# A change to a kernel

A Trainium2 kernel in raw Bass. Each change is traced through the code before it is run; then its result is given, and at the end why.

## The inputs

From the reference program:

~~~python
kernel_name = 'mk_hybrid_d2_jaxref_r8_4ea434'
~~~

The reference program's inputs, by name, type and shape:

~~~text
L0_attn_a_x: float32 [2, 1024, 128]
L0_attn_a_qkv_w: float32 [384, 128]
L0_attn_a_qkv_b: float32 [384]
L0_attn_a_out_w: float32 [128, 128]
L0_attn_a_out_b: float32 [128]
L0_attn_b_W_in: float32 [256, 128]
L0_attn_b_b_in: float32 [256]
L0_attn_b_W_s: float32 [128, 128]
L0_attn_b_b_s: float32 [128]
L0_attn_b_W_o: float32 [128, 128]
L0_attn_b_b_o: float32 [128]
L0_ffn_w_gate: int32 [384, 128]
L0_ffn_w_up: int32 [384, 128]
L0_ffn_w_down: int32 [128, 384]
L1_attn_a_W_q: float32 [128, 128]
L1_attn_a_W_k: float32 [128, 128]
L1_attn_a_W_v: float32 [128, 128]
L1_attn_a_W_o: float32 [128, 128]
L1_attn_a_W_down_kv: float32 [128, 32]
L1_attn_a_W_up_k: float32 [32, 128]
L1_attn_a_W_up_v: float32 [32, 128]
L1_attn_b_in_proj_w: float32 [560, 128]
L1_attn_b_conv_w: float32 [128, 1, 4]
L1_attn_b_conv_b: float32 [128]
L1_attn_b_out_proj_w: float32 [128, 144]
L1_attn_b_ln_g: float32 [128]
L1_attn_b_ln_b: float32 [128]
L1_attn_b_gn_g: float32 [128]
L1_attn_b_gn_b: float32 [128]
L1_attn_b_A_log: float32 [128, 16]
L1_attn_b_D: float32 [128]
L1_ffn_w1_w: float32 [512, 128]
L1_ffn_w1_s: float32 [512]
L1_ffn_w2_w: float32 [512, 128]
L1_ffn_w2_s: float32 [512]
L1_ffn_h1_w: float32 [512, 512]
L1_ffn_h1_s: float32 [512]
L1_ffn_h2_w: float32 [512, 512]
L1_ffn_h2_s: float32 [512]
L1_ffn_w3_w: float32 [128, 512]
L1_ffn_w3_s: float32 [128]
~~~

## The kernel

This version passes the check below. Parts that the changes do not touch are left out, as marked.

~~~python
from contextlib import ExitStack
import numpy as np
import concourse.bass as bass
from concourse import mybir
F32 = mybir.dt.float32
BF16 = mybir.dt.bfloat16
I32 = mybir.dt.int32
U8 = mybir.dt.uint8
ALU = mybir.AluOpType
ACT = mybir.ActivationFunctionType
AX_X = mybir.AxisListType.X
P = 128
B, S = 2, 1024
TOK = B * S
CH = 512
NCH = TOK // CH
H, HD = 16, 8
GH = 4
# ... lines 19 to 24 stand in the diff
HID0, HID1 = 384, 512
NJ0, NJ1 = HID0 // P, HID1 // P
QSCALE = 1.0 / 127.0
DS, KW = 16, 4
NKT = S // P
LAMBDA = 0.01
KP = 48
MROWS = 2
NGRP = B * NG
NEG = -1.0e30
def win_start(t):
    return min(max(QT * t - WIN, 0), CH - P)
def win_queries(t):
    return QT * t, min(QT * (t + 1), CH)
def shape_constants():
    p = np.arange(P)
    f = np.float32
    same = lambda w: (p[:, None] // w == p[None, :] // w).astype(f)
# ... lines 43 to 56 stand in the diff
        for a in range(NG):
# ... lines 58 to 64 stand in the diff
        ok = np.abs(win_start(t) + p[:, None] - np.arange(q0, q1)[None, :]) <= WIN
        m[:, q0:q1][ok] = 1
    c["window"] = m
    oh = np.zeros((P, DS // 4, 32), f)
    for i in range(DS // 4):
        oh[:, i, i] = 1.0 / P
    c["statecol"] = oh.reshape(P, -1)
    tri = np.zeros((P, 2 * DS), f)
# ... lines 73 to 76 left out
    for half in range(2):
# ... lines 78 to 88 left out
def build(nc, W, out):
    ctx = ExitStack()
    with ctx:
        def sb(name, shape, dt=F32):
            return ctx.enter_context(nc.sbuf_tensor(name, shape, dt))
        sems = {}
        def sem(name):
            if name not in sems:
                sems[name] = ctx.enter_context(nc.semaphore(name))
            return sems[name]
        PS = ctx.enter_context(nc.psum_tensor("PS", [P, 8, CH], F32))
        XP = sb("XP", [P, TOK])
        XR = sb("XR", [P, TOK])
        XN = sb("XN", [P, TOK])
        SQ = sb("SQ", [P, NCH, CH])
        loads = []
        ARENA = 124 * 1024
# ... lines 106 to 112 stand in the diff
            else:
                t = sb("w_" + name, [P, width], dt)
            loads.append((t, name))
            return t
        center, mean, ident = load("center", P), load("mean", P), load("ident", P)
        N_FIRST = len(loads)
# ... lines 119 to 129 stand in the diff
        wsT, bs_ = load("wsT", P), load("bs", 1)
        woT, bo_ = load("woT", P), load("bob", 1)
        N_EARLY = len(loads)
        w1T, w2T = load("w1T", HID1), load("w2T", HID1)
        h1T, h2T = load("h1T", NJ1 * HID1), load("h2T", NJ1 * HID1)
        w3T = load("w3T", HID1)
        scl = load("scl", 4 * NJ1 + 1)
        wqkv1, wlow = load("wqkv1", 3 * P), load("wlow", 3 * P)
        wo1 = load("wo1", NG * P)
        fixT = load("fixT", GH * P)
        minT = load("minT", 6 * P)
# ... lines 141 to 151 stand in the diff
            if at is None:
                at = arena_at[0]
                arena_at[0] += size
            assert at + size <= ARENA, (at, size)
            v = arena[:, at:at + size].bitcast(dt)
            if len(free) == 2:
                v = v.rearrange("p (a b) -> p a b", a=free[0])
            if len(free) == 3:
                v = v.rearrange("p (a b c) -> p a b c", a=free[0], b=free[1])
            if len(free) == 4:
                v = v.rearrange("p (a b c d) -> p a b c d", a=free[0], b=free[1], c=free[2])
            return v
        def chunk(c, n=CH):
            return bass.ts(c, n)
# ... lines 166 to 169 left out
        x_ready = sem("x_ready")
        x_in, w_first, w_a0, w_in, w_late = (sem(n) for n in ("x_in", "w_first", "w_a0", "w_in", "w_late"))
        consts_ready, ffn0_ready = sem("consts_ready"), sem("ffn0_ready")
        load_parts = ((w_first, 0, N_FIRST), (w_a0, N_FIRST, N_A0), (w_in, N_A0, N_EARLY), (w_late, N_EARLY, len(loads)))
        def wait_loads(eng, part):
            s, n0, n1 = load_parts[part]
            eng.wait_ge(s, 16 * (n1 - n0))
        def apart(eng):
# ... lines 178 to 184 stand in the diff
        ln_affine, ln_free = sem("ln_affine"), sem("ln_free")
        minus_half = sb("minus_half", [P, 2 * NW])
        VAR = sb("VAR", [P, 2, 2, 2 * NW])
        def spread_column(t, out_, column):
            return t.transpose(out_, column.broadcast_to((P, P)), ident[:])
        def ln_count(k, c):
            return 1 + NCH * k + c + 1
        def ln_at(bank):
            return NW * (bank % 2)
        def ln_pe(t, k, stage, src=None):
            src = src if src is not None else XP if stage < 2 else XR
            for c, bank in enumerate(LN_BANKS[k]):
                if src is XN:
                    t.wait_ge(ln_free, ln_count(k - 1, c))
                elif stage > 0:
                    t.wait_ge(x_ready, 2 + NCH * (stage - 1) + (c // 2 * 2 + 1 if stage == 2 else c))
# ... lines 201 to 209 left out
            for c, bank in enumerate(LN_BANKS[k]):
                t.wait_ge(ln_inverse, 2 * k + c // 2 + 1)
                for w in range(NW):
                    at = ln_at(bank) + w
                    mm = spread_column(t, PS[:, bank, w * P:(w + 1) * P], VAR[:, 1, c // 2, at:at + 1])
                mm.then_inc(ln_spread, 1)
        def ln_act(a, k, dst=None):
            for c, bank in enumerate(LN_BANKS[k]):
                a.wait_ge(ln_centered, NCH * k + c + 1)
                nc.scalar.activation(SQ[:, c, :], PS[:, bank, :], ACT.Square).then_inc(ln_squared, 1)
        def ln_pool(g, k):
            for half in range(2):
                g.wait_ge(ln_moved, 2 * k + half + 1)
                if half == 1:
                    g.wait_ge(ln_inverse, 2 * k + 1)
                nc.gpsimd.tensor_tensor(VAR[:, 1, half, :], VAR[:, 0, half, :], minus_half[:], ALU.pow
                                        ).then_inc(ln_inverse, 1)
        def ln_dve(v, k, dst=None, affine=None):
            dst = XN if dst is None else dst
            def move(half):
                v.wait_ge(ln_var, NCH * k + 2 * half + 2)
                b0 = min(LN_BANKS[k][2 * half:2 * half + 2])
                v.tensor_scalar(VAR[:, 0, half, :].rearrange("p (b w) -> p b w", b=2), PS[:, b0:b0 + 2, 0:NW], EPS, None,
                                ALU.add).then_inc(ln_moved, 1)
# ... lines 234 to 239 left out
            for c, bank in enumerate(LN_BANKS[k]):
# ... lines 241 to 243 left out
                if affine is None:
                    v.tensor_tensor(d, d, PS[:, bank, :], ALU.mult).then_inc(ln_free, 1)
                else:
                    v.scalar_tensor_tensor(out=d, in0=d, scalar=affine[0], in1=PS[:, bank, :],
                                           op0=ALU.mult, op1=ALU.mult).then_inc(ln_affine, 1)
                    v.wait_ge(ln_affine, c + 1)
                    v.tensor_scalar(d, d, affine[1], None, ALU.add).then_inc(ln_free, 1)
        RSUM = sb("RSUM", [P, 1, P])
        def sums_pe(t, bank, src, done):
            for a in range(NG):
                for w in range(NW):
                    mm = t.matmul(PS[32 * w:32 * w + 32, bank, 0:P], pick[:, 32 * a:32 * a + 32], src(a)[:, w * P:(w + 1) * P],
                                  start=(a == 0), stop=(a == NG - 1), skip_group_check=True)
            mm.then_inc(done, 1)
        def spread_sums_pe(t, bank, a, rsum, done):
            for w in range(NW):
                for g in range(GH):
                    row = 32 * w + GH * a + g
                    mm = t.matmul(PS[32 * g:32 * g + 32, bank, w * P:(w + 1) * P],
                                  ident[:, row:row + 1].broadcast_to((P, 32)), rsum, start=True, stop=True,
# ... lines 264 to 494 stand in the diff
        def f0_pe(t, use, k):
            def up(c, j):
                t.wait_ge(ln_free, ln_count(k, 0) + c)
                for b in range(NJ0):
                    m = NJ0 * NCH * use + NJ0 * c + b
                    r = (NJ0 * j + b) % 2
                    t.wait_ge(f0_h_free, m + 1)
# ... lines 502 to 505 left out
            def down(c, j):
                t.wait_ge(f0_h_free, 2 + NJ0 * NCH * use + NJ0 * c + NJ0)
                if j == 0:
                    t.wait_ge(ln_free, ln_count(k, NCH - 1))
                stage = (1, 3)[use]
                t.wait_ge(x_ready, 1 + NCH * stage + c)
# ... lines 512 to 520 left out
        def f0_act(a, use):
            def body(c, j):
                for b in range(NJ0):
# ... lines 524 to 526 left out
                    a.wait_ge(f0_h_free, m + 1)
                    nc.scalar.activation(F0_SG[:, r, :], PS[:, r, :], ACT.Silu).then_inc(f0_silu, 1)
            pairs(a, body)
        def f0_dve(v, use, natural):
            def up(c, j):
                for b in range(NJ0):
# ... lines 533 to 535 left out
                    v.tensor_tensor(F0_H[:, j, b, :], F0_SG[:, r, :], PS[:, 2 + r, :], ALU.mult).then_inc(f0_h_free, 1)
            def down(c, j):
                v.wait_ge(f0_y, NCH * use + c + 1)
                if natural:
                    dst = XR[:, bass.ds((c - j) * CH, S)].rearrange("p (a two) -> p a two", two=2)[:, :, j]
                    v.tensor_tensor(dst, PS[:, 4, :], XP[:, chunk(c)], ALU.add).then_inc(x_ready, 1)
                else:
                    v.tensor_tensor(XR[:, chunk(c)], PS[:, 4, :], XR[:, chunk(c)], ALU.add).then_inc(x_ready, 1)
# ... lines 544 to 548 left out
        arena_at[0] = 0
        XV, GT, SV, SA = (place([NCH, CH]) for _ in range(4))
        assert arena_at[0] <= PK_AT
        arena_at[0] = PK_AT + PK_SIZE
        SBB, HS, XS = (place([NCH, CH]) for _ in range(3))
        b0_gv, b0_gate, b0_val, b0_s, b0_sv = sem("b0_gv"), sem("b0_gate"), sem("b0_val"), sem("b0_s"), sem("b0_sv")
        b0_a, b0_b, b0_h, b0_y, b0_t = sem("b0_a"), sem("b0_b"), sem("b0_h"), sem("b0_y"), sem("b0_t")
        def b0_pe(t, k):
            for c in range(NCH + 3):
                if c < NCH:
                    t.wait_ge(ln_free, ln_count(k, c if c < 2 else NCH - 1))
# ... lines 560 to 568 left out
        def b0_act(a):
            for c in range(NCH + 1):
                if c < NCH:
                    a.wait_ge(b0_gv, c + 1)
                    nc.scalar.activation(GT[:, c, :], PS[:, 2 * c, :], ACT.Sigmoid, bias=bin_[:, 0:1]).then_inc(b0_gate, 1)
                if c >= 1:
                    a.wait_ge(b0_s, c)
                    nc.scalar.activation(SV[:, c - 1, :], PS[:, 2 * c - 1, :], ACT.Tanh, bias=bs_[:, 0:1]).then_inc(b0_sv, 1)
        def b0_dve(v):
            def scan(c):
                v.wait_ge(b0_gate, c + 1)
                v.tensor_scalar(SA[:, c, :], GT[:, c, :], -1.0, 1.0, ALU.mult, ALU.add).then_inc(b0_a, 1)
                v.wait_ge(b0_sv, c + 1)
                v.tensor_tensor(SBB[:, c, :], GT[:, c, :], SV[:, c, :], ALU.mult).then_inc(b0_b, 1)
# ... lines 583 to 588 left out
            def residual(c):
                x = slice(c * CH, (c + 1) * CH)
                v.wait_ge(b0_y, c + 1)
                v.scalar_tensor_tensor(out=XS[:, c, :], in0=PS[:, c, :], scalar=bo_[:, 0:1], in1=XN[:, x],
                                       op0=ALU.add, op1=ALU.add).then_inc(b0_t, 1)
                v.wait_ge(b0_t, c + 1)
                v.tensor_tensor(XR[:, x], XR[:, x], XS[:, c, :], ALU.add).then_inc(x_ready, 1)
# ... lines 596 to 603 left out
        arena_at[0] = 0
# ... lines 605 to 607 left out
        PK = place([NSLOT, 2, 4, S], BF16)
# ... lines 609 to 611 left out
        arena_at[0] = 0
# ... lines 613 to 722 left out
        def a1_minus_ones(g):
            g.wait_ge(x_ready, 1 + NCH)
            g.wait_ge(ln_inverse, 2 * 2)
            for i, r in enumerate((32, 96)):
                rows = PK[r:r + KP + MROWS - 32, :, 1, :, :].rearrange("p n a t -> p n (a t)")
# ... lines 728 to 789 left out
        def unit_dve(v, u):
# ... lines 791 to 793 left out
            at = S - P - q * P
# ... lines 795 to 806 left out
        def maxima_dve(v, m):
# ... lines 808 to 810 left out
            rows = slice(0, 2 * NT1)
# ... lines 812 to 861 left out
        def pv_pe(t, T):
# ... lines 863 to 869 left out
            for m, (a_, b_, q) in enumerate(layout(T)[3]):
                for g in range(GH):
                    mm = t.matmul(PS[32 * g:32 * g + 32, O_BANK, q:q + b_ - a_], VG[:, n % 2, kt, g, :],
                                  PT[:, T % 2, g, a_:b_], start=(s % NKT == 0 and m == 0), stop=(s % NKT == NKT - 1),
                                  skip_group_check=True)
            mm.then_inc(pv_free, 1)
        def exp_act(a, T, i):
            e = GH * T + i
            a0_, a1_ = layout(T)[1]
# ... lines 879 to 881 left out
        def diag_exp_act(a, T):
            at = layout(T)[2]
# ... lines 884 to 916 left out
        def last_norm_dve(v, c):
            v.wait_ge(a1_bc, c - 1)
            v.tensor_tensor(output(c, LAST), output(c, LAST), PS[:, A1_SPREAD[c], :], ALU.mult).then_inc(a1_inv, 1)
        def a1_residual_dve(v, c):
            v.wait_ge(a1_y, c + 1)
            x = XR[:, c * CH:(c + 1) * CH]
            v.tensor_tensor(x, PS[:, A1_OUT[c], :], x, ALU.add).then_inc(x_ready, 1)
# ... lines 924 to 929 left out
        def a1_pe(t):
# ... lines 931 to 940 left out
            for T in range(NSTEP):
# ... lines 942 to 976 left out
                if T == LN5_AT:
                    t.wait_ge(x_ready, 1 + NCH * 4 + 2)
# ... lines 979 to 1004 left out
                    half_out(a, n - 1, 1)
                if is_diag(T):
                    diag_exp_act(a, T)
            half_out(a, NGRP - 1, 1)
        def a1_dve(v):
# ... lines 1010 to 1016 stand in the diff
                    both_sides_dve(v, 0)
                if u == NT1 + 1:
                    maxima_dve(v, 0)
            for T in range(NSTEP):
                n, s = divmod(T, NS)
# ... lines 1022 to 1032 left out
                if s == RECIPROCAL_AT and n > 0:
                    v.wait_ge(den_in, 16 * n)
                    v.reciprocal(RS, RS).then_inc(den_r, 1)
# ... lines 1036 to 1052 left out
        def a1_sp(sp):
            sp.wait_ge(x_ready, 1 + NCH * 4)
# ... lines 1055 to 1062 left out
            def packs(n):
                for g in (1, 0, 3, 2):
                    for side, orders in ((0, ((0, 3, 0), (1, 2, 3), (2, 1, 5))), (2, ((None, 3, 0), (None, 2, 3), (None, 1, 5)))):
                        for piece, reps, at in orders:
                            rows = slice(row0(g) + at * HD, row0(g) + (at + reps) * HD)
# ... lines 1068 to 1074 left out
            def maxima(n):
                sp.wait_ge(m_l, n + 1)
                for half in range(2):
                    for k in range(2):
                        row = 64 * half + KP + k
                        dst = PK[row:row + 1, n % NSLOT, 0, :, :].rearrange("p a (t q) -> p (a t) q", q=P)
                        sp.dma_start(dst, MH[NT1 * half:NT1 * half + NT1, n % 2, k, :]).then_inc(pk_m, 16)
            def denominators(n):
                sp.wait_ge(o_free, 2 * n + 2)
                for g in range(GH):
                    sp.dma_start(dscr[n, g:g + 1, :], ON[32 * g + HD:32 * g + HD + 1, n, :]).then_inc(den_out, 16)
# ... lines 1086 to 1089 left out
            def reciprocals(n):
# ... lines 1091 to 1095 left out
                for g in range(GH):
                    sp.dma_start(RB[32 * g:32 * g + HD, :], rscr[n, g:g + 1, :].broadcast_to((HD, S))).then_inc(rec_in, 16)
# ... lines 1098 to 1123 left out
        arena_at[0] = 0
# ... lines 1125 to 1164 left out
        def spread_pe(t, pos, b, bank):
            t.wait_ge(ln_inverse, 10 + pos + 1)
            for j in range(2):
                for w in range(NW):
                    at = NW * j + w
# ... lines 1170 to 1187 left out
        def scale_dve(v, pos, b, bank, dst, affine=None):
# ... lines 1189 to 1199 left out
        def f1_pe(t, p, k0, k1):
            b = p % 2
            for k in range(k0, k1):
# ... lines 1203 to 1216 left out
                elif k < 40:
                    q, half = divmod(k - 8, 2)
# ... lines 1219 to 1229 left out
                else:
                    j, half = divmod(k - 40, 2)
# ... lines 1232 to 1238 left out
        def f1_act(a, p, k0, k1):
            for k in range(k0, k1):
                if k < 8:
# ... lines 1242 to 1245 left out
                    nc.scalar.activation(F1_SG[:, r, :], PS[:, 2 * r, :], ACT.Silu,
                                         scale=scl[:, S_W1 + blk:S_W1 + blk + 1]).then_inc(f1_silu, 1)
                elif k < 40 and k % 2 == 1:
# ... lines 1249 to 1252 left out
                    nc.scalar.activation(F1_H[F1_OUT[layer][j]][:, blk, :], PS[:, blk, :], ACT.Gelu,
                                         scale=scl[:, s0 + blk:s0 + blk + 1]).then_inc(f1_g, 1)
# ... lines 1255 to 1305 left out
        def m_evict_dve(v, c, bank0):
            j, at = c % 2, chunk(c)
# ... lines 1308 to 1737 left out
        PRELOADS = ((a1_lo_free, 8), (a1_v, 1))
        out_done = sem("out_done")
        preload = sem("preload")
        block = ctx.enter_context(nc.Block())
        @block.sync
        def _(sp):
            sp.dma_start(XP[:], W["xT"]).then_inc(x_in, 16)
            for done, n0, n1 in load_parts:
                for t, name in loads[n0:n1]:
                    sp.dma_start(t if name in early_at else t[:], W[name]).then_inc(done, 16)
            a1_sp(sp)
            for c in range(NCH):
                sp.wait_ge(x_f1, NCH + c + 1)
                sp.dma_start(out[:, chunk(c)], XR[:, chunk(c)]).then_inc(out_done, 16)
            sp.wait_ge(out_done, 16 * NCH)
        @block.tensor
        def _(t):
            t.wait_ge(x_in, 16)
# ... lines 1756 to 1762 stand in the diff
            f0_pe(t, 0, 1)
            ln_pe(t, 2, 2)
            wait_loads(t, 2)
            b0_pe(t, 2)
            ln_pe(t, 3, 3)
# ... lines 1768 to 1772 left out
        def _(a):
# ... lines 1774 to 1781 left out
            b0_act(a)
            ln_act(a, 3)
            f0_act(a, 1)
            ln_act(a, 4)
            a1_act(a)
# ... lines 1787 to 1802 stand in the diff
            v.tensor_scalar(ffn0[:], ffn0i, QSCALE, None, ALU.mult).then_inc(ffn0_ready, 1)
            a0_dve(v)
            ln_dve(v, 1)
            f0_dve(v, 0, True)
            ln_dve(v, 2)
# ... lines 1808 to 1814 left out
        def _(g):
            g.wait_ge(consts_ready, 1)
            for k in range(5):
# ... lines 1818 to 1822 left out
                if k == 3:
                    g.wait_ge(ln_inverse, 2 * 4)
                    a1_ones(g)
            a1_pool(g)
            late_pool(g)
def pad_heads(w):
    n = w.shape[1]
    r = np.zeros((P, NG, n), w.dtype)
# ... lines 1831 to 1836 stand in the diff
    i = {k: np.asarray(v) for k, v in inputs.items()}
    col = lambda a: a.reshape(-1, 1)
    w = shape_constants()
    w["xT"] = i["L0_attn_a_x"].reshape(B, S // 2, 2, P).transpose(3, 0, 2, 1).reshape(P, TOK)
# ... lines 1841 to 1847 stand in the diff
    w["wsT"], w["bs"] = i["L0_attn_b_W_s"].T, col(i["L0_attn_b_b_s"])
    w["woT"], w["bob"] = i["L0_attn_b_W_o"].T, col(i["L0_attn_b_b_o"])
    rows = lambda a: a.T.reshape(NJ1, P, -1).transpose(1, 0, 2).reshape(P, -1)
    w["w1T"], w["w2T"] = i["L1_ffn_w1_w"].T, i["L1_ffn_w2_w"].T
    w["h1T"], w["h2T"], w["w3T"] = rows(i["L1_ffn_h1_w"]), rows(i["L1_ffn_h2_w"]), rows(i["L1_ffn_w3_w"])
    w["scl"] = np.concatenate([i[f"L1_ffn_{n}_s"].reshape(-1, P).T for n in ("w1", "w2", "h1", "h2", "w3")], 1)
    w["wqkv1"] = np.concatenate([i[f"L1_attn_a_W_{n}"] for n in "qkv"], 1)
# ... lines 1855 to 1883 left out
~~~

## The check

Each version is built for the chip and then run in the instruction-level simulator with its race detector on. The run must end, and the outputs must be finite and agree with the reference within bounds. A version can fail by a data race, a semaphore race, a deadlock, NaN or inf, wrong values, a read of memory that it has not written, or a refusal by the build. The simulator fills memory that was never written with NaN and refuses most reads of bytes that still belong to an earlier tile. The race detector takes semaphore waits and drains, with what follows from them, as order. Queue order serves between TensorE's matmuls and transposes, except in the row-tile case below; on another engine it does not order a compute instruction's write after an earlier compute instruction's read, whatever the distance. It also counts as data races, when nothing orders them, two engines on one PSUM bank and 32-partition quadrant, reads included; two matmuls from different row tiles of one tiling mode into one bank and quadrant; and two Pool instructions in which different Q7 cores both read or both write the same 16 partitions, the cores being counted from each operand's start partition. A wait on an engine's compute instruction covers its earlier compute instructions. Most reads of SBUF or PSUM bytes last written under another tensor's name are refused, padding included.

## Change 1, to the kernel above

~~~diff
--- before.py
+++ after.py
@@ -19,6 +19,7 @@
 NG = H // GH
 EPS = 1e-5
 NORM_EPS = 1e-6
+TINY = 1e-37
 WIN = 8
 QT = P - 2 * WIN
 NT0 = -(-CH // QT)
@@ -43,14 +44,8 @@
     c = {}
     c["center"] = (np.eye(P) - 1.0 / P).astype(f)
     c["mean"] = np.full((P, P), 1.0 / P, f)
-    rows = np.zeros((2, P, 2 * H), f)
-    for n in range(2):
-        rows[n, :, n * H:(n + 1) * H] = p[:, None] // HD == np.arange(H)[None, :]
-    c["normrows"] = rows.transpose(1, 0, 2).reshape(P, -1)
-    back = np.zeros((CH // P, 2, P, P), f)
-    for w in range(CH // P):
-        back[w, :, 32 * w:32 * w + 32] = rows.transpose(0, 2, 1)
-    c["normback"] = back.transpose(2, 0, 1, 3).reshape(P, -1)
+    c["headsum"] = same(HD)
+    c["quad"] = (p[:, None] // HD % GH == np.arange(GH)[None, :]).astype(f)
     c["groupmean"] = same(P // 8) / 16
     pick = np.zeros((P, NG, 2, NG, GH), f)
     for g in range(GH):
@@ -58,7 +53,6 @@
             pick[32 * g + HD, a, :, a, g] = 1
     c["pick"] = pick.reshape(P, NG * 32)
     c["ident"] = np.eye(P, dtype=f)
-    c["headmask"] = (p[:, None] // HD == np.arange(H)[None, :]).astype(f)
     m = np.zeros((P, CH), f)
     for t in range(NT0):
         q0, q1 = win_queries(t)
@@ -106,7 +100,6 @@
         PK_AT, PK_SIZE = NGRP * S * 4, 2 * GH * 4 * S * 2
         arena = sb("arena", [P, ARENA], U8)
         early_at = {"ffn0i": ARENA - 4 * 3 * HID0, "window": ARENA - 4 * (3 * HID0 + CH)}
-        early_at["normback"] = early_at["window"] - 4 * 2 * CH
         def load(name, width, dt=F32):
             if name in early_at:
                 t = arena[:, early_at[name]:early_at[name] + 4 * width].bitcast(dt)
@@ -119,11 +112,9 @@
         qkvT = load("qkvT", 3 * P)
         bqk = load("bqk", 2)
         bvrow = load("bvrow", P)
-        normrows, headmask = load("normrows", 4 * H), load("headmask", H)
-        pick = load("pick", NG * 32)
-        normback = load("normback", 2 * CH)
+        headsum, quad = load("headsum", P), load("quad", GH)
         windowf = load("window", CH)
-        wo0, bo0 = load("wo0", NG * P), load("bo0", 1)
+        wo0, bo0 = load("wo0", GH * P), load("bo0", 1)
         N_A0 = len(loads)
         ffn0i = load("ffn0i", 3 * HID0, I32)
         winb, bin_ = load("winb", 2 * P), load("binb", 2)
@@ -141,11 +132,12 @@
         mout = load("mout", 2 * P)
         mvec = load("mvec", 2 + KW + 1 + 2 + 1 + DS)
         groupmean, statecol = load("groupmean", P), load("statecol", (DS // 4) * 32)
-        negrow = load("negrow", P)
+        negrow, pick = load("negrow", P), load("pick", NG * 32)
         tri = load("tri", 2 * DS)
         negb, trib = sb("negb", [P, P], BF16), sb("trib", [P, 2 * DS], BF16)
         ffn0 = sb("ffn0", [P, 3 * HID0])
         tiny = sb("tiny", [P, 32])
+        ones, eps = sb("ones", [P, 32]), sb("eps", [P, 2])
         arena_at = [0]
         def place(free, dt=F32, at=None):
             size = int(np.prod(free)) * (2 if dt == BF16 else 4)
@@ -178,7 +170,8 @@
             eng.sem_inc(passed[eng.engine], 1)
         passed = {nc.scalar.engine: sem("passed_act"), nc.vector.engine: sem("passed_dve")}
         NW = CH // P
-        LN_BANKS = {k: (4, 5, 6, 7) for k in (0, 1, 3, 7, 8)}
+        LN_BANKS = {k: (4, 5, 6, 7) for k in (0, 3, 7, 8)}
+        LN_BANKS[1] = (4, 5, 7, 6)
         LN_BANKS.update({2: (6, 7, 5, 4), 4: (6, 7, 5, 4), 5: (6, 7, 4, 5), 6: (2, 3, 6, 7)})
         ln_centered, ln_squared, ln_copied, ln_var = sem("ln_centered"), sem("ln_squared"), sem("ln_copied"), sem("ln_var")
         ln_moved, ln_inverse, ln_spread = sem("ln_moved"), sem("ln_inverse"), sem("ln_spread")
@@ -264,231 +257,251 @@
                                   skip_group_check=True)
             mm.then_inc(done, 1)
         arena_at[0] = 0
-        NKZ = 2 * GH
-        Q0, K0 = place([NCH, CH]), place([NCH, CH])
-        QS, KS = place([CH]), place([CH])
-        NRM = place([2, P])
-        VC = place([NCH, NT0, P])
-        VW = [place([NT0, H, 32]) for _ in range(2)]
-        KZ = place([NKZ, CH])
-        E0 = place([4, 2, CH])
-        OS = [place([NG, CH]) for _ in range(2)]
-        assert arena_at[0] <= early_at["normback"]
-        a0_qk, a0_v, a0_sq, a0_ssq, a0_raw = sem("a0_qk"), sem("a0_v"), sem("a0_sq"), sem("a0_ssq"), sem("a0_raw")
-        a0_vc, a0_vw, a0_root, a0_eps, a0_inv = sem("a0_vc"), sem("a0_vw"), sem("a0_root"), sem("a0_eps"), sem("a0_inv")
-        a0_back, a0_kn, a0_kz = sem("a0_back"), sem("a0_kn"), sem("a0_kz")
-        a0_kz_free, a0_s_free, a0_e_free = (sem("a0_kz_free"), sem("a0_s_free"), sem("a0_e_free"))
-        a0_o_free, a0_bc, a0_sum, a0_rs = sem("a0_o_free"), sem("a0_bc"), sem("a0_sum"), sem("a0_rs")
-        a0_on, a0_y, a0_masked = sem("a0_on"), sem("a0_y"), sem("a0_masked")
-        SBANK = [0, 1, 6, 7]
-        def a0_prep_pe(t):
-            for c in range(NCH + 1):
-                if c < NCH:
-                    x = XN[:, c * CH:(c + 1) * CH]
-                    t.wait_ge(ln_free, ln_count(0, c))
-                    if c > 0:
-                        t.wait_ge(a0_raw, 2 * c)
-                    t.matmul(PS[:, 0, :], qkvT[:, 0:P], x, start=True, stop=True)
-                    t.matmul(PS[:, 1, :], qkvT[:, P:2 * P], x, start=True, stop=True).then_inc(a0_qk, 1)
-                    if c > 0:
-                        t.wait_ge(a0_vc, c)
-                    for w in range(NT0):
-                        k0 = c * CH + win_start(w)
-                        mm = t.matmul(PS[:, 2 + w // 4, (w % 4) * P:(w % 4 + 1) * P], XN[:, k0:k0 + P],
-                                      qkvT[:, 2 * P:3 * P], start=(w % 4 == 0), stop=(w % 4 == 3 or w == NT0 - 1),
-                                      skip_group_check=True)
-                    mm.then_inc(a0_v, 1)
+        NWT = NCH * NT0
+        Q0, K0 = place([2, CH]), place([2, CH])
+        QZ = [place([GH, CH]) for _ in range(2)]
+        QKS, QKL = place([2, CH]), place([2, CH])
+        VC = [place([NT0, P]) for _ in range(2)]
+        E0 = [place([GH * GH * QT]) for _ in range(2)]
+        RD = [place([GH * QT]) for _ in range(2)]
+        OS = [place([GH, CH]) for _ in range(2)]
+        assert arena_at[0] <= early_at["window"]
+        a0_qk, a0_sq, a0_raw, a0_ss, a0_chain = sem("a0_qk"), sem("a0_sq"), sem("a0_raw"), sem("a0_ss"), sem("a0_chain")
+        a0_kn, a0_qz, a0_v, a0_vc = sem("a0_kn"), sem("a0_qz"), sem("a0_v"), sem("a0_vc")
+        a0_s, a0_s_free, a0_masked = sem("a0_s"), sem("a0_s_free"), sem("a0_masked")
+        a0_den, a0_pv, a0_rl, a0_rd, a0_on, a0_y = (sem(f"a0_{x}") for x in ("den", "pv", "rl", "rd", "on", "y"))
+        PV_BANK, DEN_BANK = 4, 5
+        def a0_banks(c):
+            return (0, 1) if c == 0 else (6, 7)
+        def a0_v_banks(c):
+            return (2, 3) if c == 0 else (7, 7)
+        def window_of(t):
+            c, w = divmod(t, NT0)
+            q0, q1 = win_queries(w)
+            return c, w, q0, q1, GH * (q1 - q0)
+        def queries(ap, n):
+            return ap.rearrange("p (h q) -> p h q", q=n)
+        def a0_qk_pe(t, c):
+            if c == 0:
+                t.wait_ge(ln_free, ln_count(0, 0))
+            else:
+                t.wait_ge(ln_free, ln_count(0, NCH - 1))
+            if c >= 2:
+                t.wait_ge(a0_vc, 2 * c)
+            if c >= 3:
+                t.wait_ge(x_ready, 1 + c - 2)
+            x = XN[:, c * CH:(c + 1) * CH]
+            for n, bank in enumerate(a0_banks(c)):
+                t.matmul(PS[:, bank, :], qkvT[:, n * P:(n + 1) * P], x, start=True, stop=True).then_inc(a0_qk, 1)
+        def a0_ss_pe(t, c):
+            for n, bank in enumerate(a0_banks(c)):
+                t.wait_ge(a0_sq, 2 * c + n + 1)
+                t.wait_ge(a0_raw, 2 * c + n + 1)
+                t.matmul(PS[:, bank, :], headsum[:], QKS[:, n, :], start=True, stop=True).then_inc(a0_ss, 1)
+        def a0_v_pe(t, c, part):
+            if c > 0:
+                t.wait_ge(a0_chain, 4 * c + 1)
+                if part == 1:
+                    t.wait_ge(a0_vc, 2 * c + 1)
+            for w in ((0, 1, 2, 3), (4,))[part]:
+                k0 = c * CH + win_start(w)
+                mm = t.matmul(PS[:, a0_v_banks(c)[part], w % 4 * P:(w % 4 + 1) * P], XN[:, k0:k0 + P], qkvT[:, 2 * P:3 * P],
+                              start=(w % 4 == 0), stop=(w in (3, 4)), skip_group_check=True)
+            mm.then_inc(a0_v, 1)
+        def a0_project_pe(t, c, heads):
+            if c + 2 < NCH:
+                t.wait_ge(a0_chain, 4 * (c + 2) + 1)
+            if c > 0:
+                t.wait_ge(x_ready, 1 + c)
+            t.wait_ge(a0_on, NT0 * (c + 1))
+            for j in heads:
+                mm = t.matmul(PS[:, 6, :], wo0[:, j * P:(j + 1) * P], OS[c % 2][:, j, :], start=(j == 0), stop=(j == GH - 1))
+            if heads[-1] == GH - 1:
+                mm.then_inc(a0_y, 1)
+        def a0_scores_pe(t, n):
+            c, w, q0, q1, m = window_of(n)
+            if w == 0:
+                t.wait_ge(a0_qz, GH * (c + 1))
+                t.wait_ge(a0_kn, 2 * (c + 1))
+            if n == 0:
+                t.wait_ge(a0_chain, 1)
+                t.wait_ge(a0_vc, 2)
+            else:
+                t.wait_ge(a0_s_free, 2 * n)
+            k0 = win_start(w)
+            for g in range(GH):
+                r = slice(32 * g, 32 * g + 32)
+                mm = t.matmul(PS[:, g, 0:m], K0[r, c % 2, k0:k0 + P], QZ[c % 2][r, :, q0:q1], start=True, stop=True,
+                              skip_group_check=True)
+            mm.then_inc(a0_s, 1)
+        def a0_values_pe(t, n):
+            c, w, q0, q1, m = window_of(n)
+            if n == 0:
+                t.wait_ge(ln_free, ln_count(0, NCH - 1))
+            else:
+                t.wait_ge(a0_rl, n)
+            t.wait_ge(a0_masked, 2 * n + 2)
+            for g in range(GH):
+                mm = t.matmul(PS[32 * g:32 * g + 32, DEN_BANK, 0:m], ones[:], E0[n % 2][:, g * m:(g + 1) * m], start=True, stop=True,
+                              skip_group_check=True)
+            mm.then_inc(a0_den, 1)
+            if n > 0:
+                t.wait_ge(a0_on, n)
+            if w == 0:
+                t.wait_ge(a0_vc, 2 * c + 2)
+            for g in range(GH):
+                mm = t.matmul(PS[32 * g:32 * g + 32, PV_BANK, 0:m], VC[c % 2][:, w, 32 * g:32 * g + 32], E0[n % 2][:, g * m:(g + 1) * m],
+                              start=True, stop=True, skip_group_check=True)
+            mm.then_inc(a0_pv, 1)
+        def a0_pe(t):
+            a0_qk_pe(t, 0)
+            a0_v_pe(t, 0, 0)
+            a0_v_pe(t, 0, 1)
+            a0_ss_pe(t, 0)
+            for n in range(NWT + 1):
+                c, w = divmod(n, NT0)
+                if n < NWT:
+                    a0_scores_pe(t, n)
+                    if c + 1 < NCH:
+                        if w == 0:
+                            a0_qk_pe(t, c + 1)
+                        if w == 1:
+                            a0_ss_pe(t, c + 1)
+                        if w == 3:
+                            a0_v_pe(t, c + 1, 0)
+                    if c > 0 and w == 2:
+                        a0_project_pe(t, c - 1, (0, 1))
+                    if c > 0 and w == 4:
+                        a0_project_pe(t, c - 1, (2, 3))
+                    if c + 1 < NCH and w == 4:
+                        a0_v_pe(t, c + 1, 1)
+                if n > 0:
+                    a0_values_pe(t, n - 1)
+            a0_project_pe(t, NCH - 1, (0, 1, 2, 3))
+        def a0_square_act(a, c):
+            for n, bank in enumerate(a0_banks(c)):
                 if c > 0:
-                    t.wait_ge(a0_inv, c)
-                    if c > 1:
-                        t.wait_ge(a0_kn, 2 * (c - 1))
-                    for n in range(2):
-                        for w in range(NW):
-                            at = (2 * w + n) * P
-                            mm = t.matmul(PS[:, 6 + n, w * P:(w + 1) * P], normback[:, at:at + P],
-                                          NRM[:, (c - 1) % 2, :], start=True, stop=True, skip_group_check=True)
-                        mm.then_inc(a0_back, 1)
-                if c < NCH:
-                    if c == 0:
-                        t.wait_ge(ln_free, ln_count(0, NCH - 1))
-                    t.wait_ge(a0_sq, 2 * c + 2)
-                    if c > 1:
-                        t.wait_ge(a0_root, c - 1)
-                    for n, sq in enumerate((QS, KS)):
-                        for w in range(NW):
-                            mm = t.matmul(PS[32 * w:32 * w + 32, 4 + c % 2, 0:P], normrows[:, 32 * n:32 * n + 32],
-                                          sq[:, w * P:(w + 1) * P], start=(n == 0), stop=(n == 1),
-                                          skip_group_check=True)
-                    mm.then_inc(a0_ssq, 1)
-        def a0_prep_act(a):
-            for c in range(NCH):
-                a.wait_ge(a0_qk, c + 1)
+                    a.wait_ge(a0_ss, 2 * c)
+                a.wait_ge(a0_qk, 2 * c + n + 1)
+                nc.scalar.activation(QKS[:, n, :], PS[:, bank, :], ACT.Square, bias=bqk[:, n:n + 1]).then_inc(a0_sq, 1)
+        def a0_norm_act(a, c, part):
+            b0 = a0_banks(c)[0]
+            if part == 0:
+                a.wait_ge(a0_ss, 2 * c + 2)
                 if c > 0:
-                    a.wait_ge(a0_ssq, c)
-                nc.scalar.activation(QS, PS[:, 0, :], ACT.Square, bias=bqk[:, 0:1]).then_inc(a0_sq, 1)
-                nc.scalar.activation(KS, PS[:, 1, :], ACT.Square, bias=bqk[:, 1:2]).then_inc(a0_sq, 1)
-                a.wait_ge(a0_ssq, c + 1)
-                if c > 1:
-                    a.wait_ge(a0_back, 2 * (c - 1))
-                nc.scalar.activation(NRM[:, c % 2, :], PS[:, 4 + c % 2, 0:P], ACT.Sqrt).then_inc(a0_root, 1)
-        def a0_prep_dve(v):
-            for c in range(NCH + 1):
-                if c < NCH:
-                    for n, raw in enumerate((Q0, K0)):
-                        v.wait_ge(a0_sq, 2 * c + n + 1)
-                        v.tensor_scalar(raw[:, c, :], PS[:, n, :], bqk[:, n:n + 1], None, ALU.add).then_inc(a0_raw, 1)
-                    v.wait_ge(a0_v, c + 1)
-                    v.tensor_tensor(VC[:, c, 0:4, :], PS[:, 2, :].rearrange("p (w d) -> p w d", w=4),
-                                    bvrow[:].rearrange("p (w d) -> p w d", w=1).broadcast_to((P, 4, P)), ALU.add)
-                    v.tensor_tensor(VC[:, c, 4, :], PS[:, 3, 0:P], bvrow[:], ALU.add).then_inc(a0_vc, 1)
-                if c > 0:
-                    for n, raw in enumerate((Q0, K0)):
-                        v.wait_ge(a0_raw, 2 * (c - 1) + n + 1)
-                        v.wait_ge(a0_back, 2 * (c - 1) + n + 1)
-                        v.tensor_tensor(raw[:, c - 1, :], raw[:, c - 1, :], PS[:, 6 + n, :], ALU.mult).then_inc(a0_kn, 1)
-                if c < NCH:
-                    v.wait_ge(a0_root, c + 1)
-                    v.tensor_scalar(NRM[:, c % 2, :], NRM[:, c % 2, :], NORM_EPS, None, ALU.add).then_inc(a0_eps, 1)
-                    v.wait_ge(a0_eps, c + 1)
-                    v.reciprocal(NRM[:, c % 2, :], NRM[:, c % 2, :]).then_inc(a0_inv, 1)
+                    a.wait_ge(a0_kn, 2 * c)
+                nc.scalar.activation(QKL, PS[:, b0:b0 + 2, :], ACT.Ln, bias=eps[:, 0:1]).then_inc(a0_chain, 1)
+                a.wait_ge(a0_chain, 4 * c + 1)
+                nc.scalar.activation(QKL, QKL, ACT.Exp, scale=0.5).then_inc(a0_chain, 1)
+            else:
+                a.wait_ge(a0_chain, 4 * c + 2)
+                nc.scalar.activation(QKL, QKL, ACT.Ln, bias=eps[:, 1:2]).then_inc(a0_chain, 1)
+                a.wait_ge(a0_chain, 4 * c + 3)
+                nc.scalar.activation(QKL, QKL, ACT.Exp, scale=-1.0).then_inc(a0_chain, 1)
+        def a0_exp_act(a, n):
+            m = window_of(n)[-1]
+            a.wait_ge(a0_s, n + 1)
+            if n > 1:
+                a.wait_ge(a0_pv, n - 1)
+            for half in range(2):
+                nc.scalar.activation(E0[n % 2][:, 2 * half * m:2 * (half + 1) * m].rearrange("p (g q) -> p g q", g=2),
+                                     PS[:, 2 * half:2 * half + 2, 0:m], ACT.Exp).then_inc(a0_s_free, 1)
+        def a0_inverse_act(a, n):
+            m = window_of(n)[-1]
+            a.wait_ge(a0_den, n + 1)
+            if n > 1:
+                a.wait_ge(a0_on, n - 1)
+            nc.scalar.activation(RD[n % 2][:, 0:m], PS[:, DEN_BANK, 0:m], ACT.Ln).then_inc(a0_rl, 1)
+            a.wait_ge(a0_rl, n + 1)
+            nc.scalar.activation(RD[n % 2][:, 0:m], RD[n % 2][:, 0:m], ACT.Exp, scale=-1.0).then_inc(a0_rd, 1)
+        def a0_act(a):
+            a0_square_act(a, 0)
+            a0_norm_act(a, 0, 0)
+            a0_norm_act(a, 0, 1)
+            for n in range(NWT + 1):
+                c, w = divmod(n, NT0)
+                if n < NWT:
+                    a0_exp_act(a, n)
+                    if c + 1 < NCH:
+                        if w == 0:
+                            a0_square_act(a, c + 1)
+                        if w in (1, 2):
+                            a0_norm_act(a, c + 1, w - 1)
+                if n > 0:
+                    a0_inverse_act(a, n - 1)
+        def a0_raw_dve(v, c):
+            for n, (raw, bank) in enumerate(zip((Q0, K0), a0_banks(c))):
+                if c >= 2:
+                    v.wait_ge(a0_qz, GH * (c - 1))
+                    v.wait_ge(a0_s, NT0 * (c - 1))
+                v.wait_ge(a0_sq, 2 * c + n + 1)
+                v.tensor_scalar(raw[:, c % 2, :], PS[:, bank, :], bqk[:, n:n + 1], None, ALU.add).then_inc(a0_raw, 1)
+        def a0_unit_dve(v, c):
+            v.wait_ge(a0_chain, 4 * c + 4)
+            v.wait_ge(a0_raw, 2 * c + 2)
+            for n, raw in enumerate((Q0, K0)):
+                v.tensor_tensor(raw[:, c % 2, :], raw[:, c % 2, :], QKL[:, n, :], ALU.mult).then_inc(a0_kn, 1)
+        def a0_v_dve(v, c, part):
+            v.wait_ge(a0_v, 2 * c + part + 1)
+            if part == 0:
+                if c >= 2:
+                    v.wait_ge(a0_pv, NT0 * (c - 1))
+                v.tensor_tensor(VC[c % 2][:, 0:4, :], PS[:, a0_v_banks(c)[0], :].rearrange("p (w d) -> p w d", w=4),
+                                bvrow[:].rearrange("p (w d) -> p w d", w=1).broadcast_to((P, 4, P)), ALU.add
+                                ).then_inc(a0_vc, 1)
+            else:
+                v.tensor_tensor(VC[c % 2][:, 4, :], PS[:, a0_v_banks(c)[1], 0:P], bvrow[:], ALU.add).then_inc(a0_vc, 1)
+        def a0_mask_dve(v, n):
+            c, w, q0, q1, m = window_of(n)
+            window = windowf[:, q0:q1].rearrange("p (o q) -> p o q", o=1).broadcast_to((P, 2 * GH, q1 - q0))
+            for half in range(2):
+                e = queries(E0[n % 2][:, 2 * half * m:2 * (half + 1) * m], q1 - q0)
+                v.wait_ge(a0_s_free, 2 * n + half + 1)
+                v.tensor_tensor(e, e, window, ALU.mult).then_inc(a0_masked, 1)
+        def a0_norm_dve(v, n):
+            c, w, q0, q1, m = window_of(n)
+            if w == 0 and c >= 2:
+                v.wait_ge(a0_y, c - 1)
+            v.wait_ge(a0_pv, n + 1)
+            v.wait_ge(a0_rd, n + 1)
+            v.tensor_tensor(OS[c % 2][:, :, q0:q1], queries(PS[:, PV_BANK, 0:m], q1 - q0), queries(RD[n % 2][:, 0:m], q1 - q0),
+                            ALU.mult).then_inc(a0_on, 1)
+        def a0_residual_dve(v, c):
+            v.wait_ge(a0_y, c + 1)
+            v.scalar_tensor_tensor(out=XP[:, chunk(c)], in0=PS[:, 6, :], scalar=bo0[:, 0:1], in1=XP[:, chunk(c)],
+                                   op0=ALU.add, op1=ALU.add).then_inc(x_ready, 1)
+        def a0_dve(v):
+            a0_raw_dve(v, 0)
+            a0_v_dve(v, 0, 0)
+            a0_v_dve(v, 0, 1)
+            a0_unit_dve(v, 0)
+            v.wait_ge(a0_kn, 2)
+            for j in range(GH):
+                v.tensor_scalar(QZ[0][:, j, :], Q0[:, 0, :], quad[:, j:j + 1], None, ALU.mult).then_inc(a0_qz, 1)
+            for n in range(NWT + 1):
+                c, w = divmod(n, NT0)
+                if n < NWT:
+                    a0_mask_dve(v, n)
+                    if c + 1 < NCH:
+                        if w == 0:
+                            a0_raw_dve(v, c + 1)
+                        if w == 2:
+                            a0_unit_dve(v, c + 1)
+                        if w in (3, 4):
+                            a0_v_dve(v, c + 1, w - 3)
+                    if c > 0 and w == 4:
+                        a0_residual_dve(v, c - 1)
+                if n > 0:
+                    a0_norm_dve(v, n - 1)
+            a0_residual_dve(v, NCH - 1)
         def a0_pool(g):
-            g.wait_ge(a0_vw, 1)
-            g.wait_ge(ln_inverse, 2 * 1)
-            for c in range(NCH):
-                g.wait_ge(a0_vc, c + 1)
-                if c > 0:
-                    g.wait_ge(a0_vw, c + 1)
-                if c > 1:
-                    g.wait_ge(a0_e_free, 4 + 8 * (c - 1))
-                nc.gpsimd.tensor_copy(VW[c % 2][:, :, :, 0:HD],
-                                      VC[:, c, :, :].rearrange("p w (h d) -> p w h d", h=H)).then_inc(a0_vw, 1)
-            g.wait_ge(a0_vw, 1 + NCH)
-        A0_SUM, A0_SPREAD, A0_OUT = (4, 0), ((4,), (1, 2)), (5, 3)
-        def a0_sums_pe(t, c, j):
-            t.wait_ge(a0_o_free, c * NG + NG + 2)
-            t.wait_ge(a0_on, 2 + c * NG)
-            sums_pe(t, A0_SUM[j], lambda a: OS[j][:, a, :], a0_sum)
-        def a0_spread_pe(t, c, a, banks):
-            if a == 0:
-                t.wait_ge(a0_rs, c + 1)
-            t.wait_ge(a0_on, 2 + c * NG + a + 1 - len(banks))
-            spread_sums_pe(t, banks[a % len(banks)], a, RSUM[:, 0, :], a0_bc)
-        def a0_project_pe(t, c, j, a):
-            if a == 0:
-                t.wait_ge(x_ready, c + 1)
-            t.wait_ge(a0_on, 2 + c * NG + a + 1)
-            mm = t.matmul(PS[:, A0_OUT[j], :], wo0[:, a * P:(a + 1) * P], OS[j][:, a, :], start=(a == 0), stop=(a == NG - 1))
-            if a == NG - 1:
-                mm.then_inc(a0_y, 1)
-        def a0_heads_pe(t, i, j):
-            c = i * 2 + j
-            if j == 0:
-                t.wait_ge(x_ready, c + 1)
-            for hp in range(10):
-                if hp < 8:
-                    t.wait_ge(a0_s_free, c * 8 + hp + 1)
-                    for h in (2 * hp, 2 * hp + 1):
-                        bank = SBANK[h % 4]
-                        t.wait_ge(a0_kz, c * H + h + 1)
-                        for w in range(NT0):
-                            q0, q1 = win_queries(w)
-                            mm = t.matmul(PS[:, bank:bank + 1, q0:q1], KZ[:, h % NKZ, win_start(w):win_start(w) + P],
-                                          Q0[:, bass.ds(c, 1), q0:q1], start=True, stop=True, skip_group_check=True)
-                        mm.then_inc(a0_kz_free, 1)
-                if hp >= 2:
-                    pr = hp - 2
-                    t.wait_ge(a0_masked, c * 8 + pr + 1)
-                    if pr % 2 == 0:
-                        t.wait_ge(a0_o_free, c * NG + pr // 2 + 1)
-                    if pr == 0:
-                        t.wait_ge(a0_vw, c + 2)
-                    for w in range(NT0):
-                        q0, q1 = win_queries(w)
-                        for h in (2 * pr, 2 * pr + 1):
-                            g = h % GH
-                            mm = t.matmul(PS[32 * g:32 * g + 32, 2 + (h // GH) % 2, q0:q1], VW[j][:, w, h, :],
-                                          E0[:, pr % 4, h % 2, q0:q1], start=(w == 0), stop=(w == NT0 - 1),
-                                          skip_group_check=True)
-                    mm.then_inc(a0_e_free, 1)
-                if j == 1:
-                    if hp == 1:
-                        a0_sums_pe(t, i * 2, 0)
-                    if 2 <= hp < 2 + NG:
-                        a0_spread_pe(t, i * 2, hp - 2, A0_SPREAD[0])
-                    if 4 <= hp < 4 + NG:
-                        a0_project_pe(t, i * 2, 0, hp - 4)
-        def a0_pe(t):
-            a0_prep_pe(t)
-            t.wait_ge(a0_kn, 2 * NCH)
-            with t.Fori(0, NCH // 2) as i:
-                a0_heads_pe(t, i, 0)
-                a0_heads_pe(t, i, 1)
-                a0_sums_pe(t, i * 2 + 1, 1)
-                for a in range(NG + 1):
-                    if a < NG:
-                        a0_spread_pe(t, i * 2 + 1, a, A0_SPREAD[1])
-                    if a > 0:
-                        a0_project_pe(t, i * 2 + 1, 1, a - 1)
-        def a0_act(a):
-            a0_prep_act(a)
-            with a.Fori(0, NCH) as c:
-                for pr in range(8):
-                    a.wait_ge(a0_kz_free, NKZ + c * H + 2 * pr + 2)
-                    a.wait_ge(a0_e_free, c * 8 + pr + 1)
-                    b0 = SBANK[(2 * pr) % 4]
-                    nc.scalar.activation(E0[:, pr % 4, :, :], PS[:, b0:b0 + 2, :], ACT.Exp).then_inc(a0_s_free, 1)
-        def a0_dve(v):
-            a0_prep_dve(v)
-            v.wait_ge(a0_kn, 2 * NCH)
-            def kz(c, h):
-                v.wait_ge(a0_kz_free, c * H + h + 1)
-                v.tensor_scalar(KZ[:, h % NKZ:h % NKZ + 1, :], K0[:, bass.ds(c, 1), :], headmask[:, h:h + 1], None,
-                                ALU.mult).then_inc(a0_kz, 1)
-            def mask(c, pr):
-                v.wait_ge(a0_s_free, 2 + c * 8 + pr + 1)
-                window = windowf.rearrange("p (o q) -> p o q", o=1).broadcast_to((P, 2, CH))
-                v.tensor_tensor(E0[:, pr % 4, :, :], E0[:, pr % 4, :, :], window, ALU.mult).then_inc(a0_masked, 1)
-            def take_o(c, j, a):
-                v.wait_ge(a0_e_free, 4 + c * 8 + 2 * a + 2)
-                v.tensor_copy(OS[j][:, a, :], PS[:, 2 + a % 2, :]).then_inc(a0_o_free, 1)
-            def invert(c, j):
-                v.wait_ge(a0_sum, c + 1)
-                v.reciprocal(RSUM[:, 0, :], PS[:, A0_SUM[j], 0:P]).then_inc(a0_rs, 1)
-            def norm_o(c, j, a):
-                v.wait_ge(a0_bc, c * NG + a + 1)
-                bank = A0_SPREAD[j][a % len(A0_SPREAD[j])]
-                v.tensor_tensor(OS[j][:, a, :], OS[j][:, a, :], PS[:, bank, :], ALU.mult
-                                ).then_inc(a0_on, 1)
-            def residual(c, j):
-                v.wait_ge(a0_y, c + 1)
-                v.scalar_tensor_tensor(out=XP[:, chunk(c)], in0=PS[:, A0_OUT[j], :], scalar=bo0[:, 0:1], in1=XP[:, chunk(c)],
-                                       op0=ALU.add, op1=ALU.add).then_inc(x_ready, 1)
-            with v.Fori(0, NCH // 2) as i:
-                for j in range(2):
-                    c = i * 2 + j
-                    if j == 0:
-                        for h in range(NKZ):
-                            kz(c, h)
-                    for hp in range(1, 10):
-                        if hp < 9:
-                            mask(c, hp - 1)
-                        if j == 1:
-                            if hp == 2:
-                                invert(i * 2, 0)
-                            if 3 <= hp < 3 + NG:
-                                norm_o(i * 2, 0, hp - 3)
-                            if hp == 8:
-                                residual(i * 2, 0)
-                        if hp % 2 == 0 and (j == 0 or hp < 6):
-                            for h in range(GH):
-                                h += NKZ + (hp - 2) // 2 * GH
-                                kz(c + h // H, h % H)
-                        if hp % 2 == 1 and hp > 1:
-                            take_o(c, j, (hp - 3) // 2)
-                invert(i * 2 + 1, 1)
-                for a in range(NG):
-                    norm_o(i * 2 + 1, 1, a)
-                residual(i * 2 + 1, 1)
+            for c in range(1, NCH):
+                g.wait_ge(a0_kn, 2 * c + 1)
+                if c >= 2:
+                    g.wait_ge(a0_s, NT0 * (c - 1))
+                for j in range(GH):
+                    nc.gpsimd.tensor_tensor(QZ[c % 2][:, j, :], Q0[:, c % 2, :], quad[:, j:j + 1].broadcast_to((P, CH)),
+                                            ALU.mult).then_inc(a0_qz, 1)
         arena_at[0] = 0
         F0_SG, F0_H = place([2, CH]), place([2, NJ0, CH])
         f0_gu, f0_silu, f0_h_free, f0_y = sem("f0_gu"), sem("f0_silu"), sem("f0_h_free"), sem("f0_y")
@@ -1010,7 +1023,7 @@
             a1_prep_dve(v)
             v.wait_ge(a1_lo_free, 8 + 4 * (NCH - 1))
             v.memset(SQ[:, 0, 0:3 * P], 0.0).then_inc(preload, 1)
-            v.wait_ge(preload, 3)
+            v.wait_ge(preload, 1)
             for u in range(LEAD):
                 unit_dve(v, u)
                 if u == NT1 - 1:
@@ -1756,7 +1769,7 @@
             wait_loads(t, 0)
             ln_pe(t, 0, 0)
             wait_loads(t, 1)
-            t.wait_ge(consts_ready, 1)
+            t.wait_ge(consts_ready, 4)
             a0_pe(t)
             ln_pe(t, 1, 1)
             t.wait_ge(ffn0_ready, 1)
@@ -1787,16 +1800,12 @@
             late_act(a)
         @block.vector
         def _(v):
-            for at, (s, n) in enumerate(((x_ready, 1), (ln_free, 1), (a0_kz_free, NKZ), (a0_s_free, 2),
-                         (a0_e_free, 4), (a0_o_free, 2), (a0_on, 2), (f0_h_free, 2)) + PRELOADS):
+            for at, (s, n) in enumerate(((x_ready, 1), (ln_free, 1), (f0_h_free, 2)) + PRELOADS):
                 v.memset(tiny[:, at:at + 1], 0.0).then_inc(s, n)
             v.memset(minus_half[:], -0.5).then_inc(consts_ready, 1)
-            v.wait_ge(x_in, 16)
-            for z in VW:
-                v.memset(z, 0.0).then_inc(preload, 1)
-            v.wait_ge(preload, 2)
-            v.memset(VW[0][:, :, :, HD:HD + 1], 1.0)
-            v.memset(VW[1][:, :, :, HD:HD + 1], 1.0).then_inc(a0_vw, 1)
+            v.memset(ones[:], 1.0).then_inc(consts_ready, 1)
+            v.memset(eps[:, 0:1], TINY).then_inc(consts_ready, 1)
+            v.memset(eps[:, 1:2], NORM_EPS).then_inc(consts_ready, 1)
             ln_dve(v, 0)
             wait_loads(v, 1)
             wait_loads(v, 2)
@@ -1831,6 +1840,12 @@
     for h in range(H):
         r[32 * (h % GH):32 * (h % GH) + HD, h // GH] = w[h * HD:(h + 1) * HD]
     return r.reshape(P, NG * n)
+def one_head_rows(w):
+    n = w.shape[1]
+    r = np.zeros((P, GH, n), w.dtype)
+    for h in range(H):
+        r[HD * h:HD * h + HD, h % GH] = w[HD * h:HD * h + HD]
+    return r.reshape(P, GH * n)
 def kernel(**inputs):
     import concourse.bacc as bacc
     from concourse.bass_utils import run_bass_kernel_spmd as run
@@ -1841,7 +1856,8 @@
     w["qkvT"] = i["L0_attn_a_qkv_w"].T
     w["bqk"] = i["L0_attn_a_qkv_b"][:2 * P].reshape(2, P).T
     w["bvrow"] = np.broadcast_to(i["L0_attn_a_qkv_b"][2 * P:], (P, P))
-    w["wo0"], w["bo0"] = pad_heads(i["L0_attn_a_out_w"].T), col(i["L0_attn_a_out_b"])
+    w["wo0"] = one_head_rows(i["L0_attn_a_out_w"].T)
+    w["bo0"] = col(i["L0_attn_a_out_b"])
     w["ffn0i"] = np.concatenate([i["L0_ffn_w_gate"].T, i["L0_ffn_w_up"].T,
                                  i["L0_ffn_w_down"].T.reshape(NJ0, P, P).transpose(1, 0, 2).reshape(P, HID0)], 1)
     w["winb"], w["binb"] = i["L0_attn_b_W_in"].T, i["L0_attn_b_b_in"].reshape(2, P).T
~~~

### Trace

1. Hunks in order.
 - `TINY` is added.
 - Constants: `normrows`, `normback` and `headmask` go; `headsum` [128,128] and `quad` [128,4] come.
 - `early_at["normback"]` goes. `pick` loads late. `wo0` keeps 4*P columns.
 - New SBUF tensors `ones` [128,32] and `eps` [128,2].
 - `LN_BANKS[1]` becomes (4,5,7,6).
 - The a0 stage is rewritten: arena tiles Q0 to OS, semaphores a0_*, banks 0-7, and PE, ACT, DVE and Pool bodies.
 - `preload` wait goes 3 to 1; `consts_ready` wait goes 1 to 4.
 - DVE start: tiny list shortened, VW memsets and the `x_in` wait removed, three memsets added.
 - Host: `one_head_rows` for `wo0`.

2. Space. Arena: Q0+K0 8192, QZ 16384, QKS+QKL 8192, VC 5120, E0 2*1792*4 = 14336, RD 3584, OS 16384: 72192 bytes, against `early_at["window"]` = 126976-6656 = 120320. Outside the arena, the printed tensors sum as follows: four 8 KiB tensors and the arena 159744; loads up to bo0 6172 (windowf lies in the arena); winb to bob 2064; w1T to scl 22596; wqkv1 to minT 10240; mout to tri 3304; negb to eps 5192; minus_half, VAR, RSUM 672. Total 209984 of about 212992. Padding of the small tensors adds a few hundred. Growth from the change is under 400 bytes. Unseen lines might hold another tensor, but nothing printed exceeds the limit.

3. Removed blocks and counts. `preload` was raised twice by the VW memsets and once in `a1_dve`; now only the latter remains, and `v.wait_ge(preload, 1)` matches. `a0_vw`, `a0_kz_free` and the rest leave with all their waits. `x_ready` still starts at 1 and gains one per residual. The removed DVE wait on `x_in`: who now orders `XP` before the residual? PE executes `t.wait_ge(x_in, 16)` and DVE waits on PE, so the order is carried.

4. Constants. `consts_ready` is raised by four DVE memsets in order. Pool's wait for 1 can only be met by the first, `minus_half`. PE waits for 4, so `ones` is written. ACT reads `eps` after `a0_ss`, which PE raises after that wait. The arithmetic 1e-37 inside Ln keeps the argument positive, and 1e-6 matches the old epsilon.

5. Projection, c=0. Q and K go to banks 0,1, V to 2,3. LN 0 holds 4-7, so there is no overlap. ACT squares bank n after `a0_qk` n+1; DVE reads it only after `a0_sq`; PE overwrites it in `a0_ss_pe` after both `a0_sq` and `a0_raw`. Ln reads banks 0:2 after `a0_ss` 2. Scores 0 wait `a0_chain` 1 and `a0_vc` 2, so banks 0-3 are free. Score strips g write bank g with row tile g: different row tiles, different banks, as the PSUM page of the Trainium skill demands. The earlier full-row writes are separated by these waits.

6. Banks 6 and 7 for c>0.
 - qk(1) at n=0 waits all of LN 0.
 - ss(1) at n=1; V(1) at n=3 waits `a0_chain` 5, so Ln has read bank 7; part 1 waits `a0_vc` 3.
 - qk(2) at n=5 waits `a0_vc` 4, which implies chain 5, so bank 6 is also read.
 - project(0) at n=7 waits chain 9 and `a0_on` 5; at n=9 it ends. Between, PE touches only banks 0-3, 4, 5 and 7, so the open group in bank 6 keeps its bits.
 - qk(3) at n=10 waits `a0_vc` 6 and `x_ready` 2, that is residual 0.
 - project(1) waits chain 13; project(2) `x_ready` 3; project(3) `x_ready` 4.
 Every earlier reader of bank 6 is covered.

7. Values. DEN bank 5, PV bank 4, column tiles 32g with all 128 rows. n=0 waits `ln_free` for all chunks. Later, DEN waits `a0_rl` n (Ln of n-1 has read) and PV waits `a0_on` n. m is 448, or 256 for the last window: below 512.

8. SBUF reuse.
 - E0[n%2]: ACT waits `a0_pv` n-1, after values n-2; DEN precedes PV on PE.
 - RD[n%2]: `a0_on` n-1.
 - OS[c%2]: `a0_y` c-1.
 - VC[c%2]: `a0_pv` 5(c-1).
 - Q0/K0: `a0_qz` 4(c-1) and `a0_s` 5(c-1).
 - QKS: `a0_ss` 2c. QKL: `a0_kn` 2c, and each in-place step waits on the chain.
 - QZ on Pool: `a0_s` 5(c-1).
 Each names the last reader, same-engine reuse included.

9. Could `a0_qz` be met by mixed increments? DVE gives 4 for c=0, Pool the rest. Pool's first waits `a0_kn` 3, from unit(1), which DVE issues after its four QZ writes; a wait on it covers them. The wait for 4 is therefore met by DVE alone. All operands of `a0_pool` begin at partition 0, so there each core keeps its own partitions. Pool's place lies in left-out lines; the old body began by waiting `ln_inverse` 2, consistent with following ln_pool 0.

10. Is there a cycle? n=0: scores 0, qk(1). ACT exp 0, square(1). DVE mask 0, raw(1). n=1: PE scores 1 wait `a0_s_free` 2, ss(1), values 0 wait `a0_masked` 2; ACT inverse 0; DVE norm 0. n=5: scores wait `a0_qz` 8 from Pool, released by `a0_kn` 3 at DVE n=2. n=9: PE project(0) precedes V(2,1); DVE evicts V(2,1), then takes residual 0: same order. n=19: residual 2; n=20: values 19, norm 19, project(3) on `a0_on` 20, residual 3. All terminate.

11. Values. `quad` picks head j inside each strip, so score column block j of bank g is head 4g+j. PV row 32g+d holds useful data only where d//8 = j; `one_head_rows` zeroes the other rows of slot h%4. They are finite, being V sums over a positive denominator, since each query sees its own key. The sum via `ones` reaches all 32 rows. `exp(-ln)` replaces the reciprocal. The score output `PS[:, g, 0:m]` is flat while the moving operand is [32,4,nq]; element counts agree, and the Trainium skill states no rule against it.

12. LN 1 on (4,5,7,6). Bank 4 and 5 readers finish before `a0_on` 20, which project(3) awaited. Bank 6 comes last, with c=3 waiting `x_ready` 5, residual 3. `ln_at` uses bank parity and `move` takes the `min`, which suits the swapped pair, as k=2 already has (5,4).

13. Weighing. No fault is found. The riskiest access is bank 6, shared by Q, the sums and the projection; `t.wait_ge(a0_chain, 4 * (c + 2) + 1)` with `t.wait_ge(x_ready, 1 + c - 2)` closes it. Residual doubt rests on unseen lines, SBUF room and the flat score output. The forecast is a pass.

Verdict before the run: it passes the check (chance of passing: 84 in 100).

### Result

The version passed the check. It also gave the right result on a Trainium2 chip.

## Why change 1 passed

A near version deadlocked:

~~~text
DeadlockException: Deadlock detected!
simulate(): machine quiescent with 61 timeline(s) still parked — deadlock:
  core 0 I-11175: parked on SemWait { wait: SyncWait { sync_type: semaphore, id: 195, ant_name: Some("pv_free"), wait_mode: sem_ge_imm, wait_value: Some(16), wait_reg: None }, receive_overhead_ns: 35 }
  core 0 I-1439: parked on SemWait { wait: SyncWait { sync_type: semaphore, id: 176, ant_name: Some("p1_free"), wait_mode: sem_ge_imm, wait_value: Some(1), wait_reg: None }, receive_overhead_ns: 29 }
[cut]
~~~

From that version to this one:

~~~diff
--- before.py
+++ after.py
@@ -1024,5 +1024,5 @@
             v.wait_ge(a1_lo_free, 8 + 4 * (NCH - 1))
             v.memset(SQ[:, 0, 0:3 * P], 0.0).then_inc(preload, 1)
-            v.wait_ge(preload, 3)
+            v.wait_ge(preload, 1)
             for u in range(LEAD):
                 unit_dve(v, u)
~~~

The change removes the two VW memsets, each ending `.then_inc(preload, 1)`. In the printed code the only increment of `preload` left is the one in `a1_dve`: `v.memset(SQ[:, 0, 0:3 * P], 0.0).then_inc(preload, 1)`. The `PRELOADS` list raises `a1_lo_free` and `a1_v`, not `preload`. So the semaphore reaches 1, and the line that keeps the kernel right is `v.wait_ge(preload, 1)`.

The near version differs only there: it keeps `v.wait_ge(preload, 3)`, a count of two old increments plus one. With one producer left the count stays at 1, so the Vector queue stops before `unit_dve(v, 0)` and everything after it on that queue is never issued. The message says `machine quiescent with 61 timeline(s) still parked`. The two waits it prints, on `pv_free` at 16 and `p1_free` at 1, are likely downstream; the printed part does not name `preload`, as the list is cut.

The rule comes from the code: a wait can end only if the remaining increments add up to its value. The new a0 stage carries its own waits for each bank and tile reuse, and the run found no race there.

The trace in hindsight. The forecast was right. Step 3 decided it: it counted two lost increments of `preload`, one left, and a wait of 1 that matches. One remark is false: step 10 calls the order at n=9 the same, but PE issues `project(0)` before V(2,1) while DVE evicts V(2,1) before residual 0. The orders are opposite, which does no harm, since V(2,1) on PE waits only for `a0_chain` 9 and `a0_vc` 5, not for residual 0. Step 9 rested on left-out lines for where Pool calls `a0_pool`, and step 2 could not see every allocation; the run settles both, since the kernel built and ended without a race. It also settles the doubt of step 11 about the flat score output against the [32, 4, nq] moving operand: the build took it and the values agreed, on the chip as well. The final ranking named bank 6 as the riskiest place; its waits held, while the near version's failure lay in the smaller hunk that step 3 had closed.

To carry over. When a change deletes instructions that increment a semaphore, add up the increments that remain and compare the sum with every later wait on that semaphore, including waits in distant functions.
